# A change to a kernel

A Trainium2 kernel in raw Bass. Each change is traced through the code before it is run; then its result is given, and at the end why.

## The inputs

The reference program's inputs, by name, type and shape:

~~~text
x: float32 [2, 1024, 256]
ctx_1024: float32 [2, 77, 256]
mask_BxS2_bf1: bool [2, 77]
mask_Bx1x1xS2_ik0: int32 [2, 1, 1, 77]
L0_attn_Wq: float32 [256, 256]
L0_attn_Wk: float32 [256, 256]
L0_attn_Wv: float32 [256, 256]
L0_attn_Wo: float32 [256, 256]
L0_attn_W_down_kv: float32 [256, 64]
L0_attn_W_up_k: float32 [64, 256]
L0_attn_W_up_v: float32 [64, 256]
L0_xattn_Wq: float32 [256, 256]
L0_xattn_bq: float32 [256]
L0_xattn_Wk: float32 [256, 256]
L0_xattn_bk: float32 [256]
L0_xattn_Wv: float32 [256, 256]
L0_xattn_bv: float32 [256]
L0_xattn_Wo: float32 [256, 256]
L0_xattn_bo: float32 [256]
L0_ffn_w1: float32 [1024, 256]
L0_ffn_b1: float32 [1024]
L0_ffn_w2: float32 [256, 1024]
L0_ffn_b2: float32 [256]
L1_attn_Wq: float32 [256, 256]
L1_attn_bq: float32 [256]
L1_attn_Wk: float32 [256, 256]
L1_attn_bk: float32 [256]
L1_attn_Wv: float32 [256, 256]
L1_attn_bv: float32 [256]
L1_attn_Wo: float32 [256, 256]
L1_attn_bo: float32 [256]
L1_attn_random_matrix: float32 [16, 64]
L1_xattn_Wq: float32 [256, 256]
L1_xattn_bq: float32 [256]
L1_xattn_Wk: float32 [256, 256]
L1_xattn_bk: float32 [256]
L1_xattn_Wv: float32 [256, 256]
L1_xattn_bv: float32 [256]
L1_xattn_Wo: float32 [256, 256]
L1_xattn_bo: float32 [256]
L1_ffn_Wg: float32 [256, 8]
L1_ffn_bg: float32 [8]
L1_ffn_W1: float32 [8, 256, 1024]
L1_ffn_b1: float32 [8, 1024]
L1_ffn_W2: float32 [8, 1024, 256]
L1_ffn_b2: float32 [8, 256]
~~~

## The kernel

This version passes the check below. Parts that the changes do not touch are left out, as marked.

~~~python
from contextlib import ExitStack
import numpy as np
import concourse.bass as bass
from concourse import mybir
F32 = mybir.dt.float32
BF16 = mybir.dt.bfloat16
U32 = mybir.dt.uint32
I32 = mybir.dt.int32
ALU = mybir.AluOpType
ACT = mybir.ActivationFunctionType
AX = mybir.AxisListType.X
P = 128
B, S, D, H = 2, 1024, 256, 16
HD = D // H
T = B * S
KD = D // P
HP = P // HD
NT = T // P
TPG = 4
NG = NT // TPG
G = TPG * P
QT = S // P
C = 77
L = 64
F = 1024
FT = F // P
# ... lines 27 to 33 stand in the diff
DECAY = 0.01 * 0.01
ROUND = 1.5 * 2.0 ** 23
def wait(eng, sem, value):
    if isinstance(value, int) and value <= 0:
        return
    eng.wait_ge(sem, value)
class Steps:
    def __init__(self, eng, sem, start=0):
        self.eng, self.sem, self.n = eng, sem, start
# ... lines 43 to 45 left out
    def wait(self):
        self.eng.wait_ge(self.sem, self.n)
class Core:
    def __init__(self, nc):
        self.nc, self.block = nc, 0
        self.sems, self.zeroed = [], []
    def sb(self, ctx, name, shape, dt=F32):
        return ctx.enter_context(self.nc.sbuf_tensor(f"{name}_sb", list(shape), dt))
    def sem(self, name):
        self.sems.append(self.nc.alloc_semaphore(name=f"b{self.block}_{name}"))
        return self.sems[-1]
    def next_block(self):
        for s in self.zeroed:
            self.nc.release_semaphore(s)
        for s in self.sems:
            self.nc.gpsimd.sem_clear(s)
        self.sems, self.zeroed = [], self.sems
        self.block += 1
# ... lines 64 to 71 left out
    def wait(self, eng):
        eng.wait_ge(self.done, 16 * len(self.copies))
def clear_slots(k, pool, zeros_set):
    pool.memset(k.zeros[:, :], 0.0).then_inc(zeros_set, 1)
    pool.wait_ge(zeros_set, 1)
    pool.dma_start(k.slots_x.rearrange("(t p) n -> p t n", p=P),
                   k.zeros[:, :].unsqueeze(1).to_broadcast([P, SLOT_TILES, SLOT])).then_inc(k.slots_zeroed, 16)
# ... lines 79 to 81 left out
def load_tokens(k, d):
    nc = k.nc
    k.next_block()
    x_in, small_in = [k.sem(f"x_in{g}") for g in range(NG)], k.sem("small_in")
    with nc.Block() as block:
        @block.sync
        def _(sp):
            for g in range(NG):
                b, q = divmod(g * TPG, QT)
                sp.dma_start(k.x[:, g * TPG:(g + 1) * TPG, :],
                             d["x"][b, q * P:(q + TPG) * P, :].rearrange("(t p) n -> p t n", p=P)).then_inc(x_in[g], 16)
            sp.dma_start(k.ident[:, :], d["c_ident"]).then_inc(small_in, 16)
            sp.dma_start(k.hmask[:, :], d["c_hmask"]).then_inc(small_in, 16)
            sp.wait_ge(small_in, 2 * 16)
        @block.vector
        def _(dve):
            for t in range(NT):
                if t % TPG == 0:
                    dve.wait_ge(x_in[t // TPG], 16)
                dve.bn_stats(k.stats[:, t, :], k.x[:, t, :])
    k.stats_known = True
def normalise(k, loads, keep=None):
    nc = k.nc
    k.next_block()
    dve_own, var_ready, std_ready = k.sem("dve_own"), k.sem("var_ready"), k.sem("std_ready")
    xn_ready, turned, xt_done, loaded = k.sem("xn_ready"), k.sem("turned"), k.sem("xt_done"), k.sem("loaded")
    with ExitStack() as c, nc.Block() as block:
# ... lines 109 to 114 left out
        if keep is None:
            ring = k.sb(c, f"xn{sid}", [P, 2 * TPG, D])
        def xn(t):
            return ring[:, t % (2 * TPG), :] if keep is None else keep[:, t, 0:D]
        @block.sync
        def _(sp):
            for dst, src in loads:
                sp.dma_start(dst, src).then_inc(loaded, 16)
            wait(sp, loaded, 16 * len(loads))
        @block.vector
        def _(dve):
# ... lines 126 to 135 left out
            own.did(dve.reciprocal(rstd[:, :], std[:, :]))
# ... lines 137 to 143 left out
            own.did(dve.reciprocal(rstd[:, :], std2[:, :]))
            own.wait()
            for t in range(NT):
# ... lines 147 to 149 left out
                dve.tensor_scalar(xn(t), k.x[:, t, :], mv[:, t, 0:1], rstd[:, t:t + 1],
                                  ALU.subtract, ALU.mult).then_inc(xn_ready, 1)
        @block.scalar
        def _(act):
            act.wait_ge(var_ready, 1)
            act.activation(std[:, :], var[:, :], ACT.Sqrt).then_inc(std_ready, 1)
            for g in range(NG):
                act.wait_ge(turned, g + 1)
                for kd in range(KD):
                    act.activation(k.xt[:, kd, g * G:(g + 1) * G], k.ps[:, 2 * (g % 2) + kd, :],
                                   ACT.Copy).then_inc(xt_done, 1)
        @block.tensor
        def _(pe):
            for g in range(NG):
                wait(pe, xt_done, KD * (g - 1))
                for j in range(TPG):
                    pe.wait_ge(xn_ready, g * TPG + j + 1)
                    for kd in range(KD):
                        last = pe.transpose(k.ps[:, 2 * (g % 2) + kd, j * P:(j + 1) * P],
                                            xn(g * TPG + j)[:, kd * P:(kd + 1) * P], k.ident[:, :])
                last.then_inc(turned, 1)
def project_out(k, w, bias, attn):
    nc = k.nc
    k.next_block()
    bias_in, biased = k.sem("bias_in"), k.sem("biased")
    turned, at_done = k.sem("turned"), k.sem("at_done")
    out_ready, added = k.sem("out_ready"), k.sem("added")
    with ExitStack() as c, nc.Block() as block:
        sid = k.block
        at = k.sb(c, f"at{sid}", [P, KD, 2, G])
        bb = k.sb(c, f"bb{sid}", [P, D])
        @block.sync
        def _(sp):
            if bias is not None:
                sp.dma_start(bb[:, :], bias.partition_broadcast(P)).then_inc(bias_in, 16)
        @block.gpsimd
        def _(pool):
            if bias is not None:
                pool.wait_ge(bias_in, 16)
                for t in range(NT):
                    pool.tensor_tensor(k.x[:, t, :], k.x[:, t, :], bb[:, :], ALU.add).then_inc(biased, 1)
        @block.tensor
        def _(pe):
            def turn(g):
                wait(pe, at_done, KD * (g - 1))
                for j in range(TPG):
                    for kd in range(KD):
                        last = pe.transpose(k.ps[:, 2 * (g % 2) + kd, j * P:(j + 1) * P],
                                            attn[:, g * TPG + j, kd * P:(kd + 1) * P], k.ident[:, :])
                last.then_inc(turned, 1)
            turn(0)
            for g in range(NG):
                if g + 1 < NG:
                    turn(g + 1)
                for j in range(TPG):
                    t = g * TPG + j
                    if j == 0:
                        pe.wait_ge(at_done, KD * (g + 1))
                    wait(pe, added, t - TPG + 1)
                    for kd in range(KD):
                        last = pe.matmul(k.ps[:, 4 + j, 0:D], at[:, kd, g % 2, j * P:(j + 1) * P], w[:, kd, :],
                                         start=kd == 0, stop=kd == KD - 1)
                    last.then_inc(out_ready, 1)
        @block.scalar
        def _(act):
            for g in range(NG):
                act.wait_ge(turned, g + 1)
                wait(act, out_ready, (g - 1) * TPG)
                for kd in range(KD):
                    act.activation(at[:, kd, g % 2, :], k.ps[:, 2 * (g % 2) + kd, :], ACT.Copy).then_inc(at_done, 1)
        @block.vector
        def _(dve):
            for t in range(NT):
                if bias is not None:
                    dve.wait_ge(biased, t + 1)
                dve.wait_ge(out_ready, t + 1)
                dve.tensor_tensor(k.x[:, t, :], k.x[:, t, :], k.ps[:, 4 + t % TPG, 0:D], ALU.add).then_inc(added, 1)
                if t > 0:
                    dve.wait_ge(added, t)
                    dve.bn_stats(k.stats[:, t - 1, :], k.x[:, t - 1, :])
            dve.wait_ge(added, NT)
            dve.bn_stats(k.stats[:, NT - 1, :], k.x[:, NT - 1, :])
        k.stats_known = True
def latent_projections(k, v_heads, fade_in, stacks, later):
    nc = k.nc
    k.next_block()
# ... lines 236 to 241 left out
    SLOTS = 6
    stored = [k.sem(f"stored{s}") for s in range(SLOTS)]
    fade_arrived = k.sem("fade_arrived")
    scale = 1.0 / 16.0
    NP = NG * 2 * KD
# ... lines 247 to 249 left out
    with ExitStack() as c, nc.Block() as block:
        wsum = k.sb(c, "wsum", [P, KD, D])
        wkv = k.sb(c, "wkv", [P, KD, L])
        lat = k.sb(c, "lat", [L, T])
        parts = k.sb(c, "parts", [P, SLOTS, 3, G], BF16)
        fade = k.sb(c, "fade", [P, 2, S])
        rest = k.sb(c, "rest", [P, 4, G])
# ... lines 257 to 261 left out
        def _(pe):
# ... lines 263 to 281 left out
            for g in range(NG):
                rows = slice(g * G, (g + 1) * G)
# ... lines 284 to 353 left out
        def _(pool):
            for e in range(NV):
                pool.wait_ge(part2_done, e + 1)
                pool.wait_ge(rest1_done, e + 1)
                pool.tensor_tensor(parts[:, e % SLOTS, 2, :], rest[:, e % 4, :], parts[:, e % SLOTS, 1, :],
                                   ALU.subtract).then_inc(part3_done, 1)
        @block.scalar
        def _(act):
            def copy_latent(g):
                act.wait_ge(lat_ready, g + 1)
                act.activation(lat[:, g * G:(g + 1) * G], k.ps[0:L, 4, :], ACT.Copy).then_inc(lat_done, 1)
            def first_part(e):
                act.wait_ge(faded, e + 1)
                wait(act, stored[e % SLOTS], 16 * (e // SLOTS))
# ... lines 368 to 390 left out
        def _(sp):
# ... lines 392 to 394 left out
            for e in range(NV):
# ... lines 396 to 399 left out
                scratch = stacks.q_scratch if s < 2 else stacks.k_scratch
                sp.wait_ge(part3_done, e + 1)
                rows = slice(b * D + m * P, b * D + (m + 1) * P)
                sp.dma_start(scratch[version, :, half, rows, :].rearrange("c p n -> p c n") if s < 2 else
                             scratch[version, :, rows, half * G:(half + 1) * G].rearrange("c p n -> p c n"),
                             parts[:, e % SLOTS, :, :]).then_inc(stored[e % SLOTS], 16)
                if e == 19:
                    for x in range(SLOTS):
                        sp.wait_ge(stored[x], 16 * len(range(x, 16, SLOTS)))
                if 20 <= e < 26:
                    load_stacks(sp, stacks, 0, e - 20)
            for x in range(SLOTS):
                sp.wait_ge(stored[x], 16 * len(range(x, NV, SLOTS)))
# ... lines 413 to 415 left out
HEADS = 4
def load_stacks(eng, stacks, g, piece):
    n, half = divmod(g, 2)
    b, first = divmod(n * HEADS, H)
    rows = slice(b * D + first * HD, b * D + (first + HEADS) * HD)
# ... lines 421 to 431 left out
def latent_attention(k, v_heads, attn, decay, inner, stacks):
# ... lines 433 to 446 left out
    PARTS = 3
# ... lines 448 to 479 left out
    with ExitStack() as c, nc.Block() as block:
# ... lines 481 to 490 left out
        inv = k.sb(c, "inv", [P, 2, TPG, HEADS])
# ... lines 492 to 500 left out
        def _(sp):
            def store_peaks(g):
                sp.wait_ge(peaks_copied, g + 1)
                sp.dma_start(stacks.q[ROWS:ROWS + PARTS, g % 3, :, :, :].rearrange("p v h n -> p (v h n)"),
                             peak_rows[:, g % 2, :]).then_inc(peaks_in, 16)
            for g in range(1, 3):
                for piece in range(6):
                    load_stacks(sp, stacks, g, piece)
            store_peaks(0)
            for g in range(1, GROUPS):
                store_peaks(g)
                if g + 2 < GROUPS:
                    sp.wait_ge(key_scored, g * UNITS)
                    for piece in range(6):
                        load_stacks(sp, stacks, g + 2, piece)
# ... lines 516 to 610 left out
        def _(pool):
# ... lines 612 to 617 left out
            def stage_values(n):
                b, first = divmod(n * HEADS, H)
                wait(pool, summed, (n - 1) * 2 * QT)
                pool.tensor_copy(vh[:, n % 2, :, :, 0:HD], v_heads[:, b * H + first:b * H + first + HEADS, :, :]).then_inc(v_staged, 1)
# ... lines 622 to 657 left out
        def _(dve):
            def weight(g):
                b, first = divmod(g // 2 * HEADS, H)
# ... lines 661 to 663 left out
                dve.reciprocal(inv[:, g % 2, :, :], o[:, :, :, HD]).then_inc(inverted, 1)
# ... lines 665 to 697 left out
            def clipped_path():
# ... lines 699 to 723 left out
                def clip_unit(g, i, h):
# ... lines 725 to 727 left out
                    wide = peak_wide[:, :, :].rearrange("p (h j) n -> p h j n", j=TPG)
# ... lines 729 to 756 left out
        def _(act):
# ... lines 758 to 774 left out
            def copy_mix(g):
                act.wait_ge(summed, (g + 1) * QT)
# ... lines 777 to 804 left out
def cross_attention(k, attn, wq, wk, wv, operands, later):
# ... lines 806 to 817 left out
    SLOTS = KD * PAIR
    UNITS = NG * SLOTS
    VW = 32
    PARTS = 3
# ... lines 822 to 825 left out
    with ExitStack() as c, nc.Block() as block:
# ... lines 827 to 846 left out
        inv = k.sb(c, f"inv{sid}", [P, 2, H])
        mix = k.sb(c, f"mix{sid}", [P, 2, SLOTS, G])
        @block.sync
        def _(sp):
            later.start(sp)
# ... lines 852 to 859 left out
        def _(pe):
# ... lines 861 to 869 left out
            def project(n):
                g, m = divmod(n, KD)
                wait(pe, q_done, n if n >= KD * 2 else n - 1)
                if n >= KD * 2:
                    pe.wait_ge(peaks_copied, 1 if n < KD * NG - 1 else 2)
# ... lines 875 to 878 left out
            def scores(t, half):
# ... lines 880 to 885 left out
                for kd in range(KD):
                    for r in range(2 * half, 2 * half + 2):
                        rows = slice(32 * r, 32 * r + 32)
# ... lines 889 to 892 left out
            def turn_peaks(g):
                pe.wait_ge(peaks_split, TPG * (g + 1))
                if g < 2:
                    pe.wait_ge(q_done, [KD * 2, KD * NG - 1][g])
# ... lines 897 to 901 left out
            def key_scores(n):
# ... lines 903 to 908 left out
                for r in range(RG):
                    rows = slice(32 * r, 32 * r + 32)
# ... lines 911 to 914 left out
                for r in range(RG):
                    rows = slice(32 * r, 32 * r + PARTS * SLOTS)
# ... lines 917 to 931 left out
            def turn_mix(t):
                g, q = divmod(t, TPG)
                pe.wait_ge(mix_copied, SLOTS * (g + 1))
                if turn_bank(t) == 7:
                    pe.wait_ge(q_done, KD * NG)
                    wait(pe, weighted, t)
                    pe.wait_ge(peaks_copied, min(NG, (t + 5) // TPG + 1))
# ... lines 939 to 975 left out
        def _(pool):
            own = Steps(pool, split_own)
            pool.memset(peak_parts[:, :, :, :, :], 0.0).then_inc(parts_zeroed, 1)
            pool.wait_ge(parts_zeroed, 1)
            for t in range(NT):
                g, j = divmod(t, TPG)
                parts = [peak_parts[:, g % 2, j, :, x * SLOTS:(x + 1) * SLOTS] for x in range(PARTS)]
                pool.wait_ge(peaked, 2 * (t + 1))
                wait(pool, peaks_turned, g - 1)
                own.did(pool.tensor_copy(parts[0], peak[:, j, :, :]))
                own.wait()
                own.did(pool.tensor_tensor(peak_rest[:, :, :], peak[:, j, :, :], parts[0], ALU.subtract))
                own.wait()
                own.did(pool.tensor_copy(parts[1], peak_rest[:, :, :]))
                own.wait()
                pool.tensor_tensor(parts[2], peak_rest[:, :, :], parts[1], ALU.subtract).then_inc(peaks_split, 1)
                pool.wait_ge(peaks_split, t + 1)
        @block.vector
        def _(dve):
# ... lines 995 to 1032 left out
            def weight(t):
                dve.wait_ge(mix_turned, t + 1)
                o = k.ps[:, turn_bank(t), :].rearrange("p (h d) -> p h d", d=VW)
                dve.reciprocal(inv[:, t % 2, :], o[:, :, HD]).then_inc(inverted, 1)
                dve.wait_ge(inverted, t + 1)
                dve.tensor_tensor(attn[:, t, 0:D].rearrange("p (h d) -> p h d", d=HD), o[:, :, 0:HD],
                                  inv[:, t % 2, :].unsqueeze(2).to_broadcast([P, H, HD]), ALU.mult).then_inc(weighted, 1)
# ... lines 1040 to 1052 left out
        def _(act):
# ... lines 1054 to 1058 left out
            def copy_peaks(g):
                act.wait_ge(peaks_turned, g + 1)
                act.activation(peak_t[:, g * G:(g + 1) * G], k.ps[:, 7, :], ACT.Copy).then_inc(peaks_copied, 1)
# ... lines 1062 to 1101 left out
        def _(sp):
            raws.start(sp)
        @block.tensor
        def _(pe):
            pe.wait_ge(summed, 3)
            pe.matmul(k.ps[:, 0, 0:2], ones[:, :], part[:, :], start=True, stop=True).then_inc(totalled, 1)
        @block.scalar
        def _(act):
            raws.wait(act)
            for i in range(2):
                act.activation(tmp[i][:, :], raws.tiles[i][:, :], ACT.Abs, accum_out=part[:, i:i + 1]).then_inc(summed, 1)
        @block.vector
        def _(dve):
            own = Steps(dve, own_sem)
            dve.memset(ones[:, :], 1.0).then_inc(summed, 1)
            raws.wait(dve)
            dve.wait_ge(totalled, 1)
            own.did(dve.tensor_scalar(mean[:, :], k.ps[:, 0, 0:2], 1.0 / (F * D), 1e-5, ALU.mult, ALU.max))
            own.wait()
            own.did(dve.reciprocal(wsc[:, :], mean[:, :]))
            own.wait()
            own.did(dve.reciprocal(winvs[:, :], wsc[:, :]))
            for i in range(2):
                own.did(dve.tensor_scalar(tmp[i][:, :], raws.tiles[i][:, :], wsc[:, i:i + 1], ROUND, ALU.mult, ALU.add))
                own.wait()
                own.did(dve.tensor_scalar(raws.tiles[i][:, :], tmp[i][:, :], -ROUND, -1.0, ALU.add, ALU.max))
                own.wait()
                own.did(dve.tensor_scalar(quants[i], raws.tiles[i][:, :], 1.0, None, ALU.min))
            own.wait()
def ternary_ffn(k, w1q, w2q, winv, b1, b2):
# ... lines 1132 to 1139 left out
    hq_ready, h_turned, hqt_done, down_ready, added = (
        k.sem("hq_ready"), k.sem("h_turned"), k.sem("hqt_done"), k.sem("down_ready"), k.sem("added"))
    NF = F // 512
    normalised, x_squared = k.sem("normalised"), k.sem("x_squared")
    with ExitStack() as c, nc.Block() as block:
# ... lines 1145 to 1162 left out
        def _(sp):
            sp.dma_start(b1b[:, :], b1.partition_broadcast(P)).then_inc(loaded, 16)
            sp.dma_start(b2b[:, :], b2.partition_broadcast(P)).then_inc(loaded, 16)
# ... lines 1166 to 1191 left out
        def _(dve):
# ... lines 1193 to 1254 left out
            for t in range(NT):
# ... lines 1256 to 1258 left out
                dve.scalar_tensor_tensor(out=k.x[:, t, :], in0=k.ps[:, 6 + t % 2, 0:D], scalar=xinv[:, t:t + 1],
                                         in1=k.x[:, t, :], op0=ALU.mult, op1=ALU.add).then_inc(added, 1)
# ... lines 1261 to 1292 left out
        def _(pe):
# ... lines 1294 to 1319 left out
            for t in range(NT):
                pe.wait_ge(hqt_done, t + 1)
                wait(pe, added, t - 1)
# ... lines 1323 to 1334 left out
def feature_attention(k, attn, wq, wk, wv, operands):
# ... lines 1336 to 1353 left out
    with ExitStack() as c, nc.Block() as block:
# ... lines 1355 to 1368 left out
        inv = k.sb(c, "l_inv", [P, 2, H])
# ... lines 1370 to 1372 left out
        def _(pe):
# ... lines 1374 to 1386 left out
            def key_features(t):
# ... lines 1388 to 1391 left out
                for kd in range(KD):
                    for a in range(2):
                        rows = slice(64 * a, 64 * a + 64)
                        last = pe.matmul(k.ps[:, 2 * (t % 2) + a, kd * 4 * M:(kd + 1) * 4 * M],
                                         pj[rows, g % 2, kd, j * P:(j + 1) * P],
                                         rbd4[rows, :, :].rearrange("p h m -> p (h m)"), start=True, stop=True)
                last.then_inc(x_ready, 1)
            def key_value(t):
                b, q = divmod(t, QT)
# ... lines 1401 to 1404 left out
                for kd in range(KD):
                    for j in range(PAIR):
                        s = kd * PAIR + j
                        for r in range(RG):
                            last = pe.matmul(k.ps[VW * r:VW * (r + 1), 7, s * M:(s + 1) * M],
                                             va[:, t, kd * HP + PAIR * r + j, :], kp[:, t % 3, r // 2, kd, 2 * (r % 2) + j, :],
                                             start=q == 0 and s == 0, stop=q == QT - 1, skip_group_check=True)
# ... lines 1412 to 1415 left out
            for t in range(NT):
# ... lines 1417 to 1419 left out
                if 1 <= j <= KD:
                    n = KD * (g + 1) + j - 1
                    project(n, wk if g + 1 < NG else wq)
                if t > 1:
                    key_value(t - 2)
            def query_features(n):
                g, u = divmod(n - KU, TPG)
                kd, half = divmod(u, 2)
                if u == 0:
                    pe.wait_ge(proj_done, KD * (NG + g + 1))
                wait(pe, feat_done, n - 1)
                for r in range(2 * half, 2 * half + 2):
                    rows = slice(32 * r, 32 * r + 32)
                    last = pe.matmul(k.ps[:, 2 * (n % 2) + r % 2, :], rbd2[rows, :, :].rearrange("p h m -> p (h m)"),
                                     pj[rows, g % 2, kd, :], start=True, stop=True)
                last.then_inc(x_ready, 1)
            def mix_values(n):
                g, u = divmod(n - KU, TPG)
                b, (kd, half) = g * TPG // QT, divmod(u, 2)
# ... lines 1439 to 1454 left out
            for n in range(KU, KU + QU + LATE):
                i = n - KU
                if i < QU:
                    query_features(n)
                    g, u = divmod(i, TPG)
                    if u < KD and g + 1 < NG:
                        project(KD * (NG + g + 1) + u, wq)
                if i < 2:
                    key_value(NT - 2 + i)
                if i == 1:
                    pe.wait_ge(kv_copied, B)
                    for b in range(B):
# ... lines 1467 to 1474 left out
        def _(act):
            def copy_proj(n):
# ... lines 1477 to 1479 left out
                bias = bk_sb if g < NG else bq_sb
# ... lines 1481 to 1495 left out
            for n in range(KU + QU + 2):
                if n < KU + QU:
# ... lines 1498 to 1501 left out
                    elif n >= KU and j < KD and g + 1 < 2 * NG:
# ... lines 1503 to 1506 left out
        def _(dve):
# ... lines 1508 to 1537 left out
            def copy_kv(b):
                dve.wait_ge(kv_used, QT * (b + 1))
                dve.tensor_copy(kvt[:, b, :, :].rearrange("p k n -> p (k n)"), k.ps[:, 7, 0:2 * P]).then_inc(kv_copied, 1)
            def spread_kv():
                dve.wait_ge(kv_turned, 1)
                src = k.ps[:, 6, :].rearrange("p (b k r n) -> p b k r n", b=B, k=KD, n=VW)
# ... lines 1544 to 1549 left out
            def weight(t):
# ... lines 1551 to 1554 left out
                dve.reciprocal(inv[:, t % 2, :], den[:, t % 2, :]).then_inc(inverted, 1)
                dve.wait_ge(inverted, t + 1)
                dve.tensor_tensor(attn[:, t, 0:D].rearrange("p (h d) -> p h d", d=HD), o[:, :, 0:HD],
                                  inv[:, t % 2, :].unsqueeze(2).to_broadcast([P, H, HD]), ALU.mult).then_inc(weighted, 1)
            own.wait()
            copy_v(0)
            for n in range(KU + QU + 1):
# ... lines 1562 to 1565 left out
                if n == QT + 1:
# ... lines 1567 to 1570 left out
                if n - KU >= LATE:
                    weight(n - KU - LATE)
            for t in range(QU - LATE + 1, NT):
                weight(t)
def route(k, r, xn, scratch, wg, bg, b1, w2, b2):
    nc = k.nc
    k.next_block()
# ... lines 1578 to 1583 left out
    numbered = k.sem("numbered")
    with ExitStack() as c, nc.Block() as block:
# ... lines 1586 to 1589 left out
        before = k.sb(c, "before", [P, P])
# ... lines 1591 to 1595 left out
        ssum = k.sb(c, "gate_sum", [P, NT])
        inv = k.sb(c, "gate_inv", [P, NT])
        best = k.sb(c, "best", [P, NT, 8])
        best_at = k.sb(c, "best_at", [P, NT, 8], U32)
        at = k.sb(c, "at_f", [P, NT, 8])
        hot = k.sb(c, "hot", [P, 2, NT, E])
# ... lines 1602 to 1608 left out
        first = k.sb(c, "first_tile", [P, E])
        place = k.sb(c, "place", [P, NT, E])
        place_r = k.sb(c, "place_r", [P, 2, NT])
        owned = k.sb(c, "owned", [P, SLOT_TILES, E])
        owner = k.sb(c, "owner", [1, SLOT_TILES])
        cwt = k.sb(c, "cwt", [E, NT, P])
        def wide(a):
            return a.unsqueeze(2).to_broadcast([P, NT, E])
        @block.sync
        def _(sp):
            sp.dma_start(wg_sb[:, :, :], wg.rearrange("(k p) n -> p k n", p=P)).then_inc(loaded, 16)
            sp.dma_start(bg_sb[:, :], bg.partition_broadcast(P)).then_inc(loaded, 16)
            sp.dma_start(b2_sb[:, :], b2).then_inc(loaded, 16)
            sp.dma_start(iota[:, :], k.iota_in).then_inc(loaded, 16)
            sp.dma_start(before[:, :], k.before_in).then_inc(loaded, 16)
            sp.dma_start(numbers[:, :], k.numbers_in).then_inc(loaded, 16)
            sp.dma_start(r.b1[:, :, :], b1.rearrange("e p k -> p e k")).then_inc(weights_in, 16)
            r.w1_in.start(sp)
            for e in range(E):
                sp.dma_start(r.w2[:, e, :, :], w2[e].rearrange("(k p) n -> p k n", p=P)).then_inc(weights_in, 16)
            sp.wait_ge(weights_in, (E + 1) * 16)
            r.w1_in.wait(sp)
        @block.gpsimd
        def _(pool):
# ... lines 1633 to 1639 stand in the diff
                                        in_=xn[:, t, :], in_offset=None).then_inc(scattered, 16)
            pool.wait_ge(scattered, 2 * NT * 16)
        @block.tensor
        def _(pe):
            pe.wait_ge(loaded, 96)
            for t in range(NT):
                for kd in range(KD):
                    last = pe.matmul(k.ps[:, 0, t * E:(t + 1) * E], k.xt[:, kd, t * P:(t + 1) * P], wg_sb[:, kd, :],
# ... lines 1648 to 1655 left out
            for g in range(NG):
# ... lines 1657 to 1664 left out
        def _(act):
            act.wait_ge(exp_ready, 1)
            act.activation(prob[:, :, :].rearrange("p t e -> p (t e)"), logit[:, :, :].rearrange("p t e -> p (t e)"),
                           ACT.Exp).then_inc(exp_done, 1)
            for g in range(NG):
                act.wait_ge(turned, g + 1)
                act.activation(cwt[:, g * TPG:(g + 1) * TPG, :].rearrange("p t n -> p (t n)"), k.ps[0:E, 1 + g, :],
                               ACT.Copy).then_inc(turned_done, 1)
        @block.vector
        def _(dve):
            own = Steps(dve, own_sem)
            def step(ins):
                own.did(ins)
                own.wait()
            dve.wait_ge(loaded, 96)
            dve.tensor_copy(xn[:, :, D], numbers[:, :]).then_inc(numbered, 1)
            dve.wait_ge(gated, 1)
            step(dve.tensor_tensor(logit[:, :, :], k.ps[:, 0, 0:NT * E].rearrange("p (t e) -> p t e", e=E),
                                   bg_sb[:, :].unsqueeze(1).to_broadcast([P, NT, E]), ALU.add))
            step(dve.tensor_reduce(m1[:, :], logit[:, :, :], AX, ALU.max))
            dve.tensor_tensor(logit[:, :, :], logit[:, :, :], wide(m1[:, :]), ALU.subtract).then_inc(exp_ready, 1)
            dve.wait_ge(exp_done, 1)
            step(dve.tensor_reduce(ssum[:, :], prob[:, :, :], AX, ALU.add))
            step(dve.reciprocal(inv[:, :], ssum[:, :]))
            step(dve.tensor_tensor(prob[:, :, :], prob[:, :, :], wide(inv[:, :]), ALU.mult))
            for t in range(NT):
                own.did(dve.max(best[:, t, :], prob[:, t, :]))
            own.wait()
            for t in range(NT):
# ... lines 1694 to 1706 stand in the diff
                step(dve.tensor_tensor(upto[:, t + 1, :], upto[:, t, :], total[:, t, :], ALU.add))
            step(dve.tensor_scalar(tiles[:, :], upto[:, NT, :], 1.0 / P, None, ALU.mult))
            step(dve.tensor_tensor(over[:, :, :], tiles[:, :].unsqueeze(2).to_broadcast([P, E, NT]),
                                   iota[:, 0:NT].unsqueeze(1).to_broadcast([P, E, NT]), ALU.is_gt))
            own.did(dve.memset(first[:, 0:1], 0.0))
            step(dve.tensor_reduce(tiles[:, :], over[:, :, :], AX, ALU.add))
            for e in range(1, E):
                step(dve.tensor_tensor(first[:, e:e + 1], first[:, e - 1:e], tiles[:, e - 1:e], ALU.add))
            step(dve.tensor_tensor(place[:, :, :], upto[:, 0:NT, :],
                                   k.ps[:, 7, 0:NT * E].rearrange("p (t e) -> p t e", e=E), ALU.add))
            step(dve.tensor_scalar(tiles[:, :], first[:, :], float(P), None, ALU.mult))
            step(dve.tensor_tensor(place[:, :, :], place[:, :, :], tiles[:, :].unsqueeze(1).to_broadcast([P, NT, E]), ALU.add))
            for n in range(2):
                step(dve.tensor_tensor(weighed[:, :, :], hot[:, n, :, :], place[:, :, :], ALU.mult))
                step(dve.tensor_reduce(place_r[:, n, :], weighed[:, :, :], AX, ALU.add))
            dve.tensor_copy(r.slot[:, :, :], place_r[:, :, :]).then_inc(placed, 1)
            step(dve.tensor_tensor(owned[:, :, :], iota[:, 0:SLOT_TILES].unsqueeze(2).to_broadcast([P, SLOT_TILES, E]),
                                   first[:, :].unsqueeze(1).to_broadcast([P, SLOT_TILES, E]), ALU.is_ge))
# ... lines 1725 to 1743 stand in the diff
    pre_ready, h_done = k.sem("pre_ready"), k.sem("h_done")
    y_ready, y_copied, to_taken = k.sem("y_ready"), k.sem("y_copied"), k.sem("to_taken")
    BODY = 2
    NB = (SLOT_TILES - 1) // BODY
    HALF = FT // 2
    idle_in, row_step = k.sem("idle_in"), k.sem("row_step")
    with ExitStack() as c, nc.Block() as block:
# ... lines 1751 to 1759 stand in the diff
        def bodies(eng, step):
            for s in range(BODY):
                step(0, s)
            with eng.Fori(1, NB - 1) as i:
                for s in range(BODY):
                    step(i, s)
            for s in range(BODY):
                step(NB - 1, s)
            step(NB, 0)
        def exists(i, s):
            return not isinstance(i, int) or i * BODY + s < SLOT_TILES
        @block.sync
        def _(sp):
            def step(i, s):
                n = i * BODY + s
# ... lines 1775 to 1781 stand in the diff
            def turn_x(i, s):
                n = i * BODY + s
                u = s % 2
                pe.wait_ge(x_in[u], (i + s // BODY + 1) * 16)
                wait(pe, x_copied, n)
                for kd in range(KD):
                    last = pe.transpose(k.ps[:, 7, (u * KD + kd) * P:(u * KD + kd + 1) * P],
                                        xs[:, u, kd * P:(kd + 1) * P], k.ident[:, :])
                last.then_inc(x_turned, 1)
            def up(i, s):
                n = i * BODY + s
# ... lines 1793 to 1803 left out
            def down(i, s):
                n = i * BODY + s
                pe.wait_ge(h_done, 2 * n + 2)
                wait(pe, y_copied, n)
                pe.nop(nofuse=True)
                e = pe.value_load(r.owner[0:1, bass.ds(n, 1)], min_val=0, max_val=E - 1)
                for f in range(FT):
                    last = pe.matmul(k.ps[:, 6, s * D:(s + 1) * D], ht[:, s, f, :],
                                     r.w2[:, bass.ds(e, 1), f, :].rearrange("p a n -> p (a n)"), start=f == 0, stop=f == FT - 1)
                last.then_inc(y_ready, 1)
            def step(i, s):
                if exists(i, s + 1):
                    up(i, s + 1)
                if exists(i, s + 2):
                    turn_x(i, s + 2)
                down(i, s)
# ... lines 1820 to 1822 left out
            bodies(pe, step)
        @block.gpsimd
        def _(pool):
            def step(i, s):
# ... lines 1827 to 1835 stand in the diff
            def copy_x(i, s):
                n = i * BODY + s
                u = s % 2
                act.wait_ge(x_turned, n + 1)
                wait(act, pre_ready, 2 * (n - 1))
                act.activation(xst[:, u, :, :].rearrange("p k n -> p (k n)"), k.ps[:, 7, u * D:(u + 1) * D],
                               ACT.Copy).then_inc(x_copied, 1)
            def hidden(i, s):
                n = i * BODY + s
                act.wait_ge(chosen, 2 * n + 2)
                wait(act, y_ready, n - 1)
                for f in range(FT):
                    if f % HALF == 0:
                        act.wait_ge(pre_ready, 2 * n + f // HALF + 1)
                    ins = act.activation(ht[:, s, f, :], k.ps[:, 2 * s + f // HALF, (f % HALF) * P:(f % HALF + 1) * P],
                                         ACT.Gelu_apprx_tanh, bias=b1[:, s, f:f + 1])
                    if f % HALF == HALF - 1:
                        ins.then_inc(h_done, 1)
            def step(i, s):
                hidden(i, s)
                if exists(i, s + 2):
                    copy_x(i, s + 2)
            copy_x(0, 0)
            copy_x(0, 1)
            bodies(act, step)
        @block.vector
        def _(dve):
            def take_rows(i, s):
                u, later = s % 2, s // BODY
                dve.wait_ge(x_in[u], (i + later + 1) * 16)
# ... lines 1866 to 1877 stand in the diff
                wait(dve, pre_ready, 2 * (n - 1))
                wait(dve, h_done, 2 * (n - 1))
                dve.nop(nofuse=True)
                e = dve.value_load(r.owner[0:1, bass.ds(n, 1)], min_val=0, max_val=E - 1)
                dve.tensor_copy(w1[:, u, :, :].rearrange("p k n -> p (k n)"),
                                r.w1[:, bass.ds(e, 1), :, :].rearrange("p a k n -> p (a k n)")).then_inc(chosen, 1)
                dve.tensor_copy(b1[:, u, :], r.b1[:, bass.ds(e, 1), :].rearrange("p a n -> p (a n)")).then_inc(chosen, 1)
            def step(i, s):
                n = i * BODY + s
                if exists(i, s + 1):
                    take_rows(i, s + 1)
                if exists(i, s + 2):
                    choose(i, s + 2)
# ... lines 1891 to 1897 stand in the diff
            take_rows(0, 0)
# ... lines 1899 to 1939 stand in the diff
       "L1_attn_random_matrix", "L1_xattn_bq", "L1_xattn_bk", "L1_xattn_bv", "L1_xattn_bo",
       "L1_ffn_Wg", "L1_ffn_bg", "L1_ffn_W1", "L1_ffn_b1", "L1_ffn_W2", "L1_ffn_b2"]
TURNED = {"wk_t": "L0_attn_Wk", "wv_t": "L0_attn_Wv", "x0q": "L0_xattn_Wq", "x0k": "L0_xattn_Wk", "x0v": "L0_xattn_Wv",
          "x0o": "L0_xattn_Wo", "x1q": "L1_xattn_Wq", "x1k": "L1_xattn_Wk", "x1v": "L1_xattn_Wv", "x1o": "L1_xattn_Wo",
# ... lines 1944 to 1948 left out
def program(nc, d, out):
    with ExitStack() as ctx:
        k = Core(nc)
        k.x = k.sb(ctx, "x", [P, NT, D])
        k.xt = k.sb(ctx, "xt", [P, KD, T])
        attn = k.sb(ctx, "attn", [P, NT, SLOT])
        k.ident = k.sb(ctx, "ident", [P, P])
        k.hmask = k.sb(ctx, "hmask", [P, HP])
        k.iota_in, k.before_in, k.numbers_in, k.idle_in = d["c_iota"], d["c_before"], d["c_numbers"], d["c_idle"]
        k.ps = ctx.enter_context(nc.psum_tensor("banks", [P, 8, 512], F32))
        k.stats, k.stats_known = k.sb(ctx, "stats", [P, NT, 6]), False
        k.zeros = k.sb(ctx, "zeros", [P, SLOT])
        k.slots_zeroed = nc.alloc_semaphore(name="slots_zeroed")
        k.slots_x = nc.dram_tensor("slots_x", (SLOT_TILES * P, SLOT), F32).ap()
        load_tokens(k, d)
        with ExitStack() as c:
            stacks = Stacks()
            stacks.q_scratch = nc.dram_tensor("q_parts", (2, 3, 2, B * D, G), BF16).ap()
            stacks.k_scratch = nc.dram_tensor("k_parts", (2, 3, B * D, S), BF16).ap()
            stacks.q = k.sb(c, "q_stack", [P, 3, 2, HEADS, G], BF16)
            stacks.k = k.sb(c, "k_stack", [P, 2, 2, HEADS, S], BF16)
            stacks.arrived = [nc.alloc_semaphore(name=f"stacks{slot}") for slot in range(3)]
# ... lines 1971 to 1975 left out
            decay = k.sb(c, "decay", [P, (2 * QT - 1) * P])
            inner = k.sb(c, "inner", [P, (2 * QT - 1) * P])
# ... lines 1978 to 1982 left out
            v_heads = k.sb(c, "v_heads", [P, B * H, QT, HD])
# ... lines 1984 to 2010 left out
        with ExitStack() as c:
# ... lines 2012 to 2015 left out
            with ExitStack() as c2:
                w, loads = square_weights(k, c2, d, ["x1q", "x1k", "x1v", "x1o"])
                operands, more = context_operands(k, c2, d, 1, d["c_mask1"], d["c_fill1"], -1e9)
                normalise(k, loads + more)
                cross_attention(k, attn, w["x1q"], w["x1k"], w["x1v"], operands, r.w1_in)
# ... lines 2021 to 2037 stand in the diff
    for _ in range(3):
        m, e = np.frexp(v)
        part = np.trunc(m * 256.0) / 256.0 * 2.0 ** e
        rows.append(part)
        v = v - part
    assert v == 0
    out = np.zeros((4, 32, P), np.float32)
    out[:, 0:3, :] = np.array(rows, np.float32)[None, :, None]
    return out.reshape(P, P)
def layout(inputs):
    a = {n: np.ascontiguousarray(inputs[n]) for n in INS}
    for n, src in TURNED.items():
        a[n] = np.ascontiguousarray(np.swapaxes(np.asarray(inputs[src]), -1, -2))
    for n in COLUMNS:
        b = np.asarray(inputs[n])
        a[n] = np.ascontiguousarray(np.swapaxes(b.reshape(b.shape[:-1] + (-1, P)), -1, -2))
    a["c_ctx_t"] = np.ascontiguousarray(np.asarray(inputs["ctx_1024"]).reshape(B * C, D).T)
    a["c_mask0"] = np.ascontiguousarray(inputs["mask_BxS2_bf1"]).view(np.uint8).reshape(B * C)
    a["c_mask1"] = np.ascontiguousarray(inputs["mask_Bx1x1xS2_ik0"]).reshape(B * C)
    for n in ("0", "1"):
        a["c_keymask" + n] = np.ascontiguousarray(a["c_mask" + n].reshape(B, C).T)
    a["c_fill0"], a["c_fill1"] = split3(-1e8), split3(-1e9)
# ... lines 2060 to 2067 stand in the diff
    for name in ("L0_attn_Wq", "L0_attn_W_up_k"):
        a[name] = np.ascontiguousarray(a[name][:, by_channel])
    a["c_minus_ones"] = np.full((3, 2 * 2 * HEADS * S // 2), 0xBF80BF80, np.uint32).view(np.float32)
    ahead = np.arange(width)[None, :] - (QT - 1) * P - np.arange(P)[:, None]
    own_tile = (np.arange(width)[None, :] >= (QT - 1) * P) & (np.arange(width)[None, :] < QT * P)
    a["c_inner"] = np.where(own_tile & (ahead > 0), np.exp(-2.0 * DECAY * ahead), 1.0).astype(np.float32)
    a["c_fade"] = np.exp(DECAY * np.array([-1.0, 1.0])[:, None] * np.arange(S)[None, :]).astype(np.float32)
    a["c_decay"] = np.exp(-DECAY * np.abs(np.arange(P)[:, None] + (QT - 1) * P - np.arange(width)[None, :])).astype(np.float32)
    return a
def kernel(**inputs):
    import concourse.bacc as bacc
    from concourse.bass_utils import run_bass_kernel_spmd
    nc = bacc.Bacc("TRN2", target_bir_lowering=False, num_devices=1)
# ... lines 2081 to 2087 stand in the diff
~~~

## The check

Each version is built for the chip and then run in the instruction-level simulator with its race detector on. The run must end, and the outputs must be finite and agree with the reference within bounds. A version can fail by a data race, a semaphore race, a deadlock, NaN or inf, wrong values, a read of memory that it has not written, or a refusal by the build. The simulator fills memory that was never written with NaN and refuses most reads of bytes that still belong to an earlier tile.

## Change 1, to the kernel above

~~~diff
--- before.py
+++ after.py
@@ -27,7 +27,8 @@
 M = 64
 E = 8
 SLOT_TILES = 2 * NT + E - 1
-SLOT = D + 2
+SLOT = D + 5
+LATER = 2 * T
 IOTA = 40
 LN_EPS = 1e-5
 CLAMP = 10000.0
@@ -1633,7 +1634,7 @@
             pool.memset(ones[:, :], 1.0).then_inc(ones_set, 1)
             pool.wait_ge(k.slots_zeroed, 16)
             pool.wait_ge(placed, 1)
-            pool.wait_ge(numbered, 2)
+            pool.wait_ge(numbered, 4)
             for n in range(2 * NT):
                 choice, t = divmod(n, NT)
                 pool.indirect_dma_start(out=scratch.x[:, :], out_offset=bass.IndirectOffsetOnAxis(ap=r.slot[:, choice, t:t + 1], axis=0),
@@ -1694,13 +1695,18 @@
                 own.did(dve.max_index(best_at[:, t, :], best[:, t, :], prob[:, t, :]))
             own.wait()
             step(dve.tensor_copy(at[:, :, :], best_at[:, :, :]))
-            dve.tensor_scalar(xn[:, :, D + 1], at[:, :, 0], 1.0, None, ALU.add).then_inc(numbered, 1)
+            dve.tensor_scalar(xn[:, :, D + 1:D + 3], at[:, :, 0:2], 1.0, None, ALU.add).then_inc(numbered, 1)
             for n in range(2):
                 own.did(dve.tensor_tensor(hot[:, n, :, :], iota[:, 0:E].unsqueeze(1).to_broadcast([P, NT, E]),
                                           wide(at[:, :, n]), ALU.is_equal))
             own.wait()
             dve.tensor_tensor(both[:, :, :], hot[:, 0, :, :], hot[:, 1, :, :], ALU.add).then_inc(hot_done, 1)
             own.did(dve.memset(upto[:, 0, :], 0.0))
+            step(dve.tensor_tensor(ssum[:, :], best[:, :, 0], best[:, :, 1], ALU.add))
+            step(dve.tensor_scalar(ssum[:, :], ssum[:, :], 1e-8, None, ALU.add))
+            step(dve.reciprocal(inv[:, :], ssum[:, :]))
+            for n in range(2):
+                dve.tensor_tensor(xn[:, :, D + 3 + n], best[:, :, n], inv[:, :], ALU.mult).then_inc(numbered, 1)
             dve.wait_ge(counted, 1)
             step(dve.tensor_copy(total[:, :, :], k.ps[:, 7, NT * E:2 * NT * E].rearrange("p (t e) -> p t e", e=E)))
             for t in range(NT):
@@ -1725,19 +1731,17 @@
             step(dve.tensor_reduce(r.owned[:, :], owned[:, :, :], AX, ALU.add))
             step(dve.tensor_scalar(owner[:, :], r.owned[0:1, :], -1.0, None, ALU.add))
             own.did(dve.tensor_copy(r.owner[:, :], owner[:, :]))
-            step(dve.tensor_tensor(ssum[:, :], best[:, :, 0], best[:, :, 1], ALU.add))
-            step(dve.tensor_scalar(ssum[:, :], ssum[:, :], 1e-8, None, ALU.add))
-            step(dve.reciprocal(inv[:, :], ssum[:, :]))
+            dve.wait_ge(numbered, 4)
             for n in range(2):
-                step(dve.tensor_tensor(r.weight[:, n, :], best[:, :, n], inv[:, :], ALU.mult))
-                step(dve.tensor_tensor(hot[:, n, :, :], hot[:, n, :, :], wide(r.weight[:, n, :]), ALU.mult))
+                step(dve.tensor_tensor(hot[:, n, :, :], hot[:, n, :, :], wide(xn[:, :, D + 3 + n]), ALU.mult))
             dve.tensor_tensor(cw[:, :, :], hot[:, 0, :, :], hot[:, 1, :, :], ALU.add).then_inc(cw_done, 1)
             for t in range(NT):
                 dve.wait_ge(b2_ready, t + 1)
                 dve.tensor_tensor(k.x[:, t, :], k.x[:, t, :], k.ps[:, 5 + t % 2, 0:D], ALU.add).then_inc(b2_added, 1)
-def experts(k, r, scratch):
+def experts(k, r, scratch, out):
     nc = k.nc
     k.next_block()
+    out_in = k.sem("out_in")
     x_in = [k.sem(f"x_in{u}") for u in range(2)]
     y_out = [k.sem(f"y_out{u}") for u in range(2)]
     x_turned, x_copied, chosen = k.sem("x_turned"), k.sem("x_copied"), k.sem("chosen")
@@ -1751,9 +1755,10 @@
         w1 = k.sb(c, "tile_w1", [P, 2, KD, F])
         b1 = k.sb(c, "tile_b1", [P, 2, FT])
         xs = k.sb(c, "slots_x", [P, 2, SLOT])
-        is_best = k.sb(c, "is_best", [P, 2])
+        shares = k.sb(c, "shares", [P, 2, 2])
+        share = k.sb(c, "share", [P, 2])
         to = k.sb(c, "output_row", [P, 2], U32)
-        idle = k.sb(c, "idle_rows", [P, SLOT_TILES])
+        spare = k.sb(c, "spare_rows", [P, 1])
         xst = k.sb(c, "slots_xt", [P, 2, KD, P])
         ys = k.sb(c, "slots_y", [P, 2, D])
         ht = k.xt[:, 0, :].rearrange("p (u f n) -> p u f n", u=2, f=FT)
@@ -1775,7 +1780,9 @@
                 wait(sp, x_turned, n - 1)
                 wait(sp, to_taken, n - 1)
                 sp.dma_start(xs[:, s, :], scratch.x[bass.ds(n * P, P), :]).then_inc(x_in[s], 16)
-            sp.dma_start(idle[:, :], k.idle_in).then_inc(idle_in, 16)
+            sp.dma_start(spare[:, :], k.idle_in).then_inc(idle_in, 16)
+            sp.dma_start(out[0:T, :].rearrange("(t p) n -> p t n", p=P), k.x[:, :, :]).then_inc(out_in, 16)
+            sp.dma_start(out[T:T + P, :], k.zeros[:, 0:D]).then_inc(out_in, 16)
             bodies(sp, step)
         @block.tensor
         def _(pe):
@@ -1827,9 +1834,14 @@
                 n = i * BODY + s
                 pool.wait_ge(to_taken, n + 1)
                 pool.wait_ge(y_copied, n + 1)
+                if s > 0:
+                    pool.wait_ge(y_out[s - 1], (i + 1) * 16)
+                elif not (isinstance(i, int) and i == 0):
+                    pool.wait_ge(y_out[BODY - 1], i * 16)
                 pool.nop(nofuse=True)
-                pool.indirect_dma_start(out=scratch.y[:, :], out_offset=bass.IndirectOffsetOnAxis(ap=to[:, s:s + 1], axis=0),
-                                        in_=ys[:, s, :], in_offset=None).then_inc(y_out[s], 16)
+                pool.indirect_dma_start(out=out[:, :], out_offset=bass.IndirectOffsetOnAxis(ap=to[:, s:s + 1], axis=0),
+                                        in_=ys[:, s, :], in_offset=None, compute_op=ALU.add).then_inc(y_out[s], 16)
+            pool.wait_ge(out_in, 2 * 16)
             bodies(pool, step)
         @block.scalar
         def _(act):
@@ -1866,12 +1878,14 @@
                 if not (isinstance(i, int) and i + later == 0):
                     dve.wait_ge(y_out[u], (i + later) * 16)
                 tile = bass.ds(i * BODY + s, 1)
-                dve.tensor_tensor(is_best[:, u:u + 1], xs[:, u, D + 1:SLOT], r.owned[:, tile], ALU.is_equal).then_inc(row_step, 1)
-                dve.wait_ge(row_step, 2 * (i * BODY + s) + 1)
-                dve.scalar_tensor_tensor(out=is_best[:, u:u + 1], in0=is_best[:, u:u + 1], scalar=float(T), in1=xs[:, u, D:D + 1],
-                                         op0=ALU.mult, op1=ALU.add).then_inc(row_step, 1)
-                dve.wait_ge(row_step, 2 * (i * BODY + s) + 2)
-                dve.tensor_tensor(to[:, u:u + 1], is_best[:, u:u + 1], idle[:, tile], ALU.max).then_inc(to_taken, 1)
+                dve.scalar_tensor_tensor(out=to[:, u:u + 1], in0=xs[:, u, D:D + 1], scalar=float(LATER), in1=spare[:, :],
+                                         op0=ALU.add, op1=ALU.min).then_inc(to_taken, 1)
+                dve.tensor_tensor(shares[:, u, :], xs[:, u, D + 1:D + 3], r.owned[:, tile].to_broadcast([P, 2]),
+                                  ALU.is_equal).then_inc(row_step, 1)
+                dve.wait_ge(row_step, 3 * (i * BODY + s) + 1)
+                dve.tensor_tensor(shares[:, u, :], shares[:, u, :], xs[:, u, D + 3:SLOT], ALU.mult).then_inc(row_step, 1)
+                dve.wait_ge(row_step, 3 * (i * BODY + s) + 2)
+                dve.tensor_tensor(share[:, u:u + 1], shares[:, u, 0:1], shares[:, u, 1:2], ALU.add).then_inc(row_step, 1)
             def choose(i, s):
                 n = i * BODY + s
                 u = s % 2
@@ -1891,7 +1905,8 @@
                 dve.wait_ge(y_ready, n + 1)
                 if not (isinstance(i, int) and i == 0):
                     dve.wait_ge(y_out[s], i * 16)
-                dve.tensor_copy(ys[:, s, :], k.ps[:, 6, s * D:(s + 1) * D]).then_inc(y_copied, 1)
+                dve.wait_ge(row_step, 3 * n + 3)
+                dve.tensor_scalar(ys[:, s, :], k.ps[:, 6, s * D:(s + 1) * D], share[:, s:s + 1], None, ALU.mult).then_inc(y_copied, 1)
             choose(0, 0)
             choose(0, 1)
             dve.wait_ge(idle_in, 16)
@@ -1899,41 +1914,6 @@
             bodies(dve, step)
             for s in range(BODY):
                 dve.wait_ge(y_out[s], (NB + (s == 0)) * 16)
-def combine(k, r, scratch, out):
-    nc = k.nc
-    k.next_block()
-    y_in = [k.sem(f"y_in{u}") for u in range(TPG)]
-    added, stored = k.sem("added"), k.sem("stored")
-    with nc.Block() as block:
-        rows = k.xt[:, :, :].rearrange("p k n -> p (k n)").rearrange("p (u t n) -> p u t n", u=TPG, n=D)
-        @block.sync
-        def _(sp):
-            def fetch(n):
-                g, choice = divmod(n, 2)
-                wait(sp, added, (n - TPG + 1) * TPG)
-                first = SLOT_TILES * P + (1 - choice) * T + g * G
-                sp.dma_start(rows[:, n % TPG, :, :], scratch.y[first:first + G, :].rearrange("(t p) n -> p t n", p=P)
-                             ).then_inc(y_in[n % TPG], 16)
-            for n in range(2 * NG):
-                fetch(n)
-        @block.vector
-        def _(dve):
-            for n in range(2 * NG):
-                g, choice = divmod(n, 2)
-                dve.wait_ge(y_in[n % TPG], 16 * (n // TPG + 1))
-                wait(dve, added, n * TPG)
-                for j in range(TPG):
-                    t = g * TPG + j
-                    dve.scalar_tensor_tensor(out=k.x[:, t, :], in0=rows[:, n % TPG, j, :], scalar=r.weight[:, choice, t:t + 1],
-                                             in1=k.x[:, t, :], op0=ALU.mult, op1=ALU.add).then_inc(added, 1)
-        @block.scalar
-        def _(act):
-            for g in range(NG):
-                act.wait_ge(added, 2 * TPG * (g + 1))
-                b, q = divmod(g * TPG, QT)
-                act.dma_start(out[b, q * P:(q + TPG) * P, :].rearrange("(t p) n -> p t n", p=P),
-                              k.x[:, g * TPG:(g + 1) * TPG, :]).then_inc(stored, 16)
-            act.wait_ge(stored, NG * 16)
 INS = ["x", "L0_attn_W_down_kv", "L0_attn_W_up_k", "L0_attn_W_up_v", "L0_attn_Wq", "L0_attn_Wo",
        "L0_xattn_bq", "L0_xattn_bk", "L0_xattn_bv", "L0_xattn_bo", "L0_ffn_b1", "L0_ffn_b2",
        "L1_attn_Wq", "L1_attn_bq", "L1_attn_Wk", "L1_attn_bk", "L1_attn_Wv", "L1_attn_bv", "L1_attn_Wo", "L1_attn_bo",
@@ -2021,17 +2001,14 @@
                 project_out(k, w["x1o"], d["L1_xattn_bo"], attn)
             r.w2 = k.sb(c, "experts_w2", [P, E, FT, D])
             r.slot = k.sb(c, "slot", [P, 2, NT], U32)
-            r.weight = k.sb(c, "choice_weight", [P, 2, NT])
             r.owned = k.sb(c, "tile_owned", [P, SLOT_TILES])
             r.owner = k.sb(c, "tile_owner", [1, SLOT_TILES], I32)
             scratch = Slots()
             scratch.x = k.slots_x
-            scratch.y = nc.dram_tensor("outputs_y", (2 * T + SLOT_TILES * P, D), F32).ap()
             r.b1 = k.sb(c, "experts_b1", [P, E, FT])
             normalise(k, [], keep=attn)
             route(k, r, attn, scratch, d["L1_ffn_Wg"], d["L1_ffn_bg"], d["L1_ffn_b1"], d["L1_ffn_W2"], d["L1_ffn_b2"])
-            experts(k, r, scratch)
-            combine(k, r, scratch, out)
+            experts(k, r, scratch, out)
 COLUMNS = ["L0_xattn_bq", "L0_xattn_bk", "L1_attn_bq", "L1_attn_bk", "L1_xattn_bq", "L1_xattn_bk", "L1_ffn_b1"]
 def split3(v):
     rows = []
@@ -2060,8 +2037,8 @@
     a["c_ident"] = np.eye(P, dtype=np.float32)
     a["c_hmask"] = (np.arange(P)[:, None] // HD == np.arange(HP)[None, :]).astype(np.float32)
     a["c_iota"] = np.repeat(np.arange(IOTA, dtype=np.float32)[None, :], P, axis=0)
-    a["c_idle"] = np.ascontiguousarray(np.arange(SLOT_TILES * P, dtype=np.float32).reshape(SLOT_TILES, P).T)
-    a["c_numbers"] = np.ascontiguousarray((SLOT_TILES * P + np.arange(T, dtype=np.float32)).reshape(NT, P).T)
+    a["c_idle"] = T + np.arange(P, dtype=np.float32)[:, None]
+    a["c_numbers"] = np.ascontiguousarray((np.arange(T, dtype=np.float32) - LATER).reshape(NT, P).T)
     a["c_before"] = np.triu(np.ones((P, P), np.float32), 1)
     width = (2 * QT - 1) * P
     by_channel = np.arange(D).reshape(H // HEADS, HEADS, HD).transpose(0, 2, 1).reshape(D)
@@ -2081,7 +2058,7 @@
     arrays = layout(inputs)
     d = {n: nc.dram_tensor(f"in_{n}", a.shape, mybir.dt.from_np(a.dtype), kind="ExternalInput").ap()
          for n, a in arrays.items()}
-    out = nc.dram_tensor("out_0", (B, S, D), F32, kind="ExternalOutput").ap()
+    out = nc.dram_tensor("out_0", (T + P, D), F32, kind="ExternalOutput").ap()
     program(nc, d, out)
     got = run_bass_kernel_spmd(nc, [{f"in_{n}": a for n, a in arrays.items()}], core_ids=[0])
-    return got.results[0]["out_0"]
+    return np.asarray(got.results[0]["out_0"])[0:T].reshape(B, S, D)
~~~

### Trace

1. Hunks in order.
 - Constants: `SLOT = D + 5` (261), `LATER = 2 * T` (4096).
 - `route`, pool: `numbered` threshold goes from 2 to 4.
 - `route`, DVE: columns D+1:D+3 of `xn` get both expert numbers plus 1, and D+3 and D+4 get the normalised weights. The weight arithmetic moves ahead of `counted`.
 - `route`, tail: `hot` is scaled from `xn`, after `numbered` 4.
 - `experts`: new `out`, `out_in`, `shares`, `share` and `spare`. `is_best` and `idle` go.
 - SP: a `spare` load and two stores into `out`.
 - Pool: the scatter goes to `out` with `compute_op=ALU.add`, chained on `y_out`, after `out_in` 32.
 - `take_rows`: `to` comes first with `to_taken`, then three share instructions on `row_step`.
 - `ys` is scaled by `share`.
 - `combine`, `r.weight` and `scratch.y` are removed; constants and output shape change.

2. Does `numbered` reach 4? The increments are the `tensor_copy` of `numbers` (1), the D+1:D+3 `tensor_scalar` (1) and the loop over `n` (2). The total is 4, all from DVE, so the pool's scatter sees all five extra columns. DVE itself waits for 4 before reading `xn[:, :, D + 3 + n]` as the scale for `hot`. This closes.

3. Are `ssum` and `inv` safe to reuse earlier? Their former readers went through `step`, which waits. `best` is complete at the `own.wait()` after the `max` loop. Each new link of the chain ends in `step`. `inv` is not written again in the printed lines. No hazard there.

4. What of `attn`, `k.zeros` and `slots_x`? All are shaped by `SLOT`, and `clear_slots` zeroes 261 columns. An unfilled row therefore has number 0, expert fields 0 and weights 0. SBUF growth is 3·16·4 = 192 B in `attn`, 12 B in `zeros`, 2·3·4 = 24 B in `xs` and 28 B for `shares`, `share` and `spare`, with other buffers removed; too small to pursue.

5. Row numbers: a filled row holds token − 4096. `(xs + LATER) min spare` gives min(token, 2048 + p) = token, since token < 2048. An unfilled row gives min(4096, 2048 + p) = 2048 + p, inside `out` of T + P rows. All values are exact in fp32. Could an index repeat inside one scatter? A tile belongs to one expert, so its tokens differ, and spare rows differ by partition. The Trainium skill's DMA page warns that a repeated destination in one accumulating scatter loses an addend; that condition does not arise here.

6. Are separate accumulates ordered? The same page says that an accumulate must wait for an earlier DMA's semaphore. For s = 1 the pool waits `y_out[0]` ≥ (i+1)·16. For s = 0 it waits `y_out[1]` ≥ i·16. Trips: n = 0 has no wait; n = 1 waits `y_out[0]` 16; n = 2 (i = 1) waits `y_out[1]` 16; the last, n = 38 (i = NB = 19), waits `y_out[1]` 304 = 19·16, which tiles 1, 3, …, 37 supply. The initial stores of `k.x` and zeros are covered by `pool.wait_ge(out_in, 2 * 16)`. GpSimd is the issuer that the page requires for accumulation. Closed.

7. Share arithmetic within DVE: `is_equal` raises `row_step` to 3n+1, which is waited for; the product raises it to 3n+2, also waited for; the sum raises it to 3n+3, which the `ys` instruction awaits. For rewriting `share[u]` at n+2, `take_rows` waits on `y_out[u]`, whose scatter waited on `y_copied`, so the old reader is finished. `to` is protected by the same wait. One PSUM tensor input and a `[P, 1]` scalar is legal for VectorE.

8. Who protects `xs`? The old order put `to_taken` on the last instruction, after both readers of `xs` had been waited for through `row_step`. The new order puts `to_taken` on the first instruction. Two further instructions then read the same buffer: `xs[:, u, D + 1:D + 3]` in `is_equal`, and `xs[:, u, D + 3:SLOT]` in the product.

9. SP's side is fully printed: `wait(sp, x_turned, n - 1)`, `wait(sp, to_taken, n - 1)`, then `sp.dma_start(xs[:, s, :], ...)`. For n = 2, s = 0, SP needs `x_turned` ≥ 1 and `to_taken` ≥ 1. Tile 0's `to` instruction supplies the second. At that moment tile 0's `is_equal` may not have run, and the product still sits behind `row_step` 1. The DMA writes all 261 columns of `xs[:, 0, :]`, including 257 to 260.

10. Could another wait order them? `x_turned` comes from PE, which waits on `x_in[u]` and `x_copied`, not on `row_step`. SP never waits on `row_step`, `y_copied` or `y_out`. The first threshold, 1, is met by tile 0 alone, so no later DVE work is implied. A middle trip, n = 20, needs `to_taken` ≥ 19, met by tile 18's first instruction, with tile 18's share reads outstanding. The last, n = 38, needs 37, met by tile 36 in the same way. DMA latency makes a read of tile n's data in place of tile n−2's unlikely in timing, but it is not an ordering.

11. Remaining places: `ht` uses `k.xt`, which the removed `combine` no longer shares. `k.x` is only read in `experts` by the printed lines. DVE's wait on `idle_in` covers `spare`. The final DVE waits give `y_out[0]` 20·16 and `y_out[1]` 19·16, matching 39 tiles.

12. Weighing: numbering, accumulation order and indices hold. The unordered pair is the SP load of tile n into `xs` against DVE's two share reads of tile n−2. It exists from tile 2 onward on every schedule as a missing edge. The forecast is that the race detector reports it on `xs`.

Verdict before the run: it fails with a data race (chance of passing: 8 in 100).

### Result

The version failed with a data race.

~~~text
RaceCondition: Single-core race (core 0)
WRITE(slots_x_sb) without proper synchronization with prior op READ(slots_x_sb) which is DVE instruction #1606, but this WRITE is only synchronized with DVE instructions through #1605. The current op is SDMA packets on HWDGE queue of SP (qSPDynamicHW) engines 0,1,2,3,4,5,6,7,8,9,10,11,12,13,14,15 (#282 on engine 0).
Prior Instruction I-25247 : DVE TensorTensor out=[dt.float32@shares_sb_set:[[4, 128], [1, 2]]] in=[dt.float32@slots_x_sb_set+257:[[522, 128], [1, 2]], dt.float32@tile_owned_sb_set:[[39, 128], [0, 2]]] op=AluOpType.is_equal  update:S[b19_row_step]++1
Current Instruction I-24276 :  SP DMACopy out=[dt.float32@slots_x_sb_set:[[522, 128], [1, 261]], R64[SP_bcreg0_lo:SP_bcreg0_hi]] in=[dt.float32@slots_x_set:R[SP_tmp_24274][[261, 128], [1, 261]], R64[SP_bcreg0_lo:SP_bcreg0_hi]] queue=qSPDynamicHW mode=Copy oob_is_err=True cce_op=AluOpType.bypass single_packet=False ant_dge_precooked=True  update:S[b19_x_in0]+=16
  F
~~~

## Trying a fix

Steps 8 to 10 found it: DVE #1606, I-25247, is `is_equal` at offset 257; SP's I-24276 refills `slots_x_sb`, synchronized only through #1605. The message is cut at "F". `to_taken` must follow both share reads, so its instruction moves behind the product's wait.

~~~diff
--- before.py
+++ after.py
@@ -1879,6 +1879,4 @@
                     dve.wait_ge(y_out[u], (i + later) * 16)
                 tile = bass.ds(i * BODY + s, 1)
-                dve.scalar_tensor_tensor(out=to[:, u:u + 1], in0=xs[:, u, D:D + 1], scalar=float(LATER), in1=spare[:, :],
-                                         op0=ALU.add, op1=ALU.min).then_inc(to_taken, 1)
                 dve.tensor_tensor(shares[:, u, :], xs[:, u, D + 1:D + 3], r.owned[:, tile].to_broadcast([P, 2]),
                                   ALU.is_equal).then_inc(row_step, 1)
@@ -1886,4 +1884,6 @@
                 dve.tensor_tensor(shares[:, u, :], shares[:, u, :], xs[:, u, D + 3:SLOT], ALU.mult).then_inc(row_step, 1)
                 dve.wait_ge(row_step, 3 * (i * BODY + s) + 2)
+                dve.scalar_tensor_tensor(out=to[:, u:u + 1], in0=xs[:, u, D:D + 1], scalar=float(LATER), in1=spare[:, :],
+                                         op0=ALU.add, op1=ALU.min).then_inc(to_taken, 1)
                 dve.tensor_tensor(share[:, u:u + 1], shares[:, u, 0:1], shares[:, u, 1:2], ALU.add).then_inc(row_step, 1)
             def choose(i, s):
~~~

When `to_taken` rises, both share reads have been waited for through `row_step` 3n+2, and the signalling instruction is itself the last reader of `xs`. SP's existing wait then covers all three reads. Counts are unchanged: three on `row_step` and one on `to_taken` per tile, so no new deadlock is expected. The sum reads only `shares`. The remaining risk is a fault hidden behind the first, most likely in the accumulating scatters. Chance of passing: 84 in 100.

The patched version passed the check.

The pass confirms that, with `to_taken` raised after both share reads, the check finds no race on `xs`; the patched version was not run on a chip. It cures the fault without a new wait, since `row_step` 3n+2 was already awaited. It gives up only the early release of the buffer: SP's refill can no longer overlap the share reads.

## Why change 1 failed

A buffer's release must follow its last read. The rule comes from the code and the message. Before the change, `to_taken` stood on the last instruction, and `row_step` waits covered both earlier `xs` readers. The order that the failing version lacks is missing on a chip too: a late DVE read could take tile n's experts and weights for tile n−2. Whether timing would expose it was not run.

The trace in hindsight. The forecast was right, by the real cause. Steps 8 to 10 decided it, and their recounts hold: SP's threshold is 1 for n = 2, 19 for n = 20 (tile 18) and 37 for n = 38 (tile 36). Also `numbered` is 1 + 1 + 2 = 4, and `y_out[1]` reaches 19·16 = 304. The patched version's pass is consistent, in the simulator, with the closings of steps 2 to 7: numbering, row indices, the chained accumulates and the share arithmetic. No second fault was named.

To carry over. When instructions that read a DMA-filled buffer are added or reordered, check that the waits before the next load cover every read of the buffer, on each engine that reads it. A semaphore raised by an engine's first read does not cover that engine's later ones; one raised when its last read completes, or later, does.
